# A change to a kernel

A Trainium2 kernel in raw Bass. Each change is traced through the code before it is run; then its result is given, and at the end why.

## The inputs

From the reference program:

~~~python
kernel_name = 'mk_perceiver_d2_seqx_r4_8c0ce6'
~~~

The reference program's inputs, by name, type and shape:

~~~text
x: float32 [2, 256, 256]
ctx_1024: float32 [2, 4096, 256]
mask_1x1xSxS2_ik1: int32 [1, 1, 256, 4096]
L0_xattn_wq: float32 [256, 256]
L0_xattn_wk: float32 [256, 256]
L0_xattn_wv: float32 [256, 256]
L0_xattn_wo: float32 [256, 256]
L0_xattn_rel_bias: float32 [32, 16]
L0_attn_W_in: float32 [256, 1024]
L0_attn_conv_w: float32 [512, 1, 4]
L0_attn_conv_b: float32 [512]
L0_attn_W_x: float32 [512, 33]
L0_attn_A_log: float32 [512, 16]
L0_attn_D_param: float32 [512]
L0_attn_W_out: float32 [512, 256]
L0_ffn_W_r: float32 [256, 256]
L0_ffn_W_k: float32 [256, 256]
L0_ffn_W_v: float32 [256, 256]
L0_ffn_mu_r: float32 [256]
L0_ffn_mu_k: float32 [256]
L1_xattn_Wq: float32 [256, 256]
L1_xattn_bq: float32 [256]
L1_xattn_Wk: float32 [256, 256]
L1_xattn_bk: float32 [256]
L1_xattn_Wv: float32 [256, 256]
L1_xattn_bv: float32 [256]
L1_xattn_Wo: float32 [256, 256]
L1_xattn_bo: float32 [256]
L1_attn_time_decay: float32 [256]
L1_attn_time_first: float32 [256]
L1_attn_key_w: float32 [256, 256]
L1_attn_value_w: float32 [256, 256]
L1_attn_recep_w: float32 [256, 256]
L1_attn_out_w: float32 [256, 256]
L1_ffn_w_gate: float32 [1024, 256]
L1_ffn_w_up: float32 [1024, 256]
L1_ffn_w_down: float32 [256, 1024]
~~~

## The kernel

This version passes the check below. Parts that the changes do not touch are left out, as marked.

~~~python
from contextlib import ExitStack
import numpy as np
import concourse.bass as bass
from concourse import mybir
F32 = mybir.dt.float32
BF16 = mybir.dt.bfloat16
I32 = mybir.dt.int32
ALU = mybir.AluOpType
ACT = mybir.ActivationFunctionType
AX = mybir.AxisListType
B, T, D = 2, 256, 256
S = 4096
H, DH = 16, 16
R = B * T
RT = R // 128
KC = D // 128
CH = 512
NCH = B * S // CH
HG = 4
NG = H // HG
NT = S // 128
QT = NT // 4
VW = DH + 1
ROWS = 6 * DH
KROWS = ROWS + 3
DI = 512
DC = DI // 128
NS = 16
NB = 32
TW = 512
RW = 384
VEC = 640
FI = 1024
FC = FI // 128
MASKED = -1e20
LOWEST = -3.0e38
ROUND = 12582912.0
EPS = 1e-5
UNITS = 2 * HG * (S // CH)
SPREAD = 28
def units_before(i):
    return min(UNITS, -(-UNITS * i // SPREAD))
def unit(u):
    q, r = divmod(u, UNITS // 4)
    hh, r = divmod(r, 4)
    tt, c2 = divmod(r, 2)
    return q, hh, tt, 2 * q + c2
def build(nc, A, out):
    ctx = ExitStack()
    with ctx:
        def sb(name, shape, dt):
            return ctx.enter_context(nc.sbuf_tensor(name, shape, dt))
        sems = {}
        def sem(name):
            if name not in sems:
                sems[name] = ctx.enter_context(nc.semaphore(name))
            return sems[name]
        k_dram = [nc.dram_tensor(f"k_parts{L}", (H, 3 * DH, B * S), BF16, kind="Internal").ap() for L in range(2)]
        v_dram = [nc.dram_tensor(f"v_ones{L}", (NG, 128, B * NT * HG * VW), F32, kind="Internal").ap() for L in range(2)]
        q_dram = [nc.dram_tensor(f"q_parts{L}", (3, H * DH, R), BF16, kind="Internal").ap() for L in range(2)]
        bias_dram = nc.dram_tensor("bias_parts", (H, 3, 2 * VEC), BF16, kind="Internal").ap()
        x = sb("x", [128, RT, D], F32)
        xn = sb("xn", [128, RT, D], F32)
        xnT = sb("xnT", [128, KC, R], F32)
        wo_pad = sb("wo_pad", [128, NG, D], F32)
        identf = sb("identf", [128, 128], F32)
        identb = sb("identb", [128, 128], BF16)
        flipb = sb("flipb", [128, 128], BF16)
        zsel = sb("zsel", [128, HG], F32)
        onesf = sb("onesf", [128, 128], F32)
        bcself = sb("bcself", [96, 32], F32)
        bcsel = sb("bcsel", [96, 32], BF16)
        stats = sb("stats", [128, RT, 6], F32)
        mv = sb("mv", [128, RT, 2], F32)
        vare = sb("vare", [128, RT], F32)
        nhalf = sb("nhalf", [128, RT], F32)
        rstd = sb("rstd", [128, RT], F32)
        mx = sb("mx", [128, 8, 8], F32)
        mneg = sb("mneg", [128, 8], F32)
        mres = sb("mres", [128, 8], F32)
        mparts = sb("mparts", [128, 3, 8], BF16)
        zr = sb("zr", [128, 64], F32)
        cols = sb("cols", [128, 64], F32)
        fsc = sb("fsc", [128, 48], F32)
        acoef = sb("acoef", [128, DC * NS], F32)
        Kz = [sb(f"Kz{b}", [128, HG, S], BF16) for b in range(B)]
        Tz = sb("Tz", [128, H * 3 * TW], BF16)
        Vz = sb("Vz", [128, B, NT * HG * VW], F32)
        Qz = sb("Qz", [128, H * R], BF16)
        Pz = sb("Pz", [128, 8960], F32)
        OT = sb("OT", [128, NG, R], F32)
        PS = ctx.enter_context(nc.psum_tensor("PS", [128, 8, 512], F32))
        K0, K1 = (Kz[b][:, :, :].rearrange("p h s -> p (h s)").bitcast(F32) for b in range(B))
        Vf = Vz[:, :, :].rearrange("p a b -> p (a b)")
        Qf = Qz[:, :].bitcast(F32)
        OTf = OT[:, :, :].rearrange("p g r -> p (g r)")
        junk = Pz[:, 8192:8960].bitcast(BF16).rearrange("p (a n) -> p a n", a=3)
        def probs(i):
            return Pz[:, 1024 * (i % 4):1024 * (i % 4) + 1024]
        def ctxb(s):
            return Pz[:, 1024 * s:1024 * s + 1024].rearrange("p (k s) -> p k s", k=KC)
        def kb(s, half, part):
            o = 2048 + 1536 * s + 256 * (3 * half + part)
            return Pz[:, o:o + 256].bitcast(BF16)
        def kres(half):
            return Pz[:, 5120 + 512 * half:5632 + 512 * half]
        def vb(s):
            return Pz[:, 6144 + 1088 * s:6144 + 1088 * s + 1088].rearrange("p (g w) -> p g w", g=NG)
        def tile3(zone, o, c, n):
            return zone[:, o:o + c * n].rearrange("p (c n) -> p c n", c=c)
        wk = [tile3(Vf, 0, KC, D), tile3(K0, 0, KC, D)]
        wv = [tile3(Vf, 512, KC, D), tile3(K0, 512, KC, D)]
        wq = [tile3(Vf, 1024, KC, D), tile3(Pz, 1536, KC, D)]
        win = tile3(K0, 1536, KC, 2 * DI)
        wx = tile3(K0, 3584, DC, 2 * NS + 1)
        wout = tile3(K0, 3716, DC, D)
        wr = tile3(Pz, 0, KC, D)
        wkey = tile3(Pz, 512, KC, D)
        wval = tile3(Pz, 1024, KC, D)
        relb = Vf[0:NB, 1600:1600 + H]
        onehot = Vf[0:NB, 1664:1664 + 2 * VEC]
        bvec = OTf[0:H, 128:128 + 2 * VEC]
        bres = Vf[0:H, 2944:2944 + 2 * VEC]
        bpart = [z.bitcast(BF16) for z in (OTf[0:H, 1408:1408 + VEC], K1[0:H, 3600:3600 + VEC], bres[:, 0:VEC])]
        bias_rows = Tz[:, 0:HG * 3 * RW].rearrange("p (h n) -> p h n", n=RW)
        bias_cols = Tz[:, HG * 3 * RW:HG * 3 * (RW + TW)].rearrange("p (h n) -> p h n", n=TW)
        qf = [tile3(K1, 0, 2, R), tile3(Pz, 2048, 2, R)]
        qr = [tile3(K1, 1024, 2, R), tile3(Pz, 3072, 2, R)]
        qpart = [[tile3(z, o + 512 * a, 2, R // 2).bitcast(BF16) for a in range(3)] for z, o in ((K1, 2048), (Qf, 0))]
        bo_row = Pz[:, 8640:8896]
        maskall = Tz[:, 0:4 * S]
        masks = Tz[:, 0:2 * S].rearrange("p (t s) -> p t s", t=2)
        maskTs = Tz[:, 2 * S:4 * S].rearrange("p (i t) -> p i t", i=NT)
        gateq = Tz[:, 4 * S:4 * S + KC * FI].rearrange("p (k n) -> p k n", k=KC)
        upq = Tz[:, 4 * S + KC * FI:4 * S + 2 * KC * FI].rearrange("p (k n) -> p k n", k=KC)
        downq = Tz[:, 4 * S + 2 * KC * FI:4 * S + 2 * KC * FI + FC * D].rearrange("p (k n) -> p k n", k=FC)
        maski = [K0[:, 6400:7424].bitcast(I32), K1[:, 7168:8192].bitcast(I32)]
        XW = T + 3
        xin = K1[:, 0:DC * B * XW].rearrange("p (m b t) -> p m b t", m=DC, b=B)
        xc = tile3(K1, 2072, DC, R)
        uu = tile3(K1, 4120, DC, R)
        dt = K1[:, 6168:6680]
        abar = [tile3(Vf, 0, DC, R), tile3(K1, 0, DC, R)]
        dbx = [tile3(Vf, 2048, DC, R), tile3(K1, 2072, DC, R)]
        res = tile3(Qf, 0, DC, R)
        Bc = [Qf[:, 2048:2560], Qf[:, 3072:3584]]
        Cc = [Qf[:, 2560:3072], Qf[:, 3584:4096]]
        tmp = Qf[:, 3072:3584]
        tmp2 = Qf[:, 3584:4096]
        hc = tile3(OTf, 0, DC, R)
        bcp = Tz[0:96, 24064:24576]
        bt32 = Pz[0:32, 8320:8576].bitcast(BF16)
        yg = tile3(K1, 0, DC, R)
        xcd = hc
        ysum = [PS[:, m_, :] for m_ in range(2)] + \
            [Tz[:, 4 * S + 1024 * m_:4 * S + 1024 * m_ + 1024].bitcast(F32) for m_ in range(2)]
        xr = tile3(Vf, 0, KC, R)
        xk = tile3(Vf, 1024, KC, R)
        rg = tile3(Vf, 2048, RT, D)
        ka = tile3(Qf, 0, KC, R)
        kq = tile3(Qf, 1024, KC, R)
        gated = tile3(Qf, 2048, RT, D)
        CB, CD, CW = 0, 4, 8
        CMR, CMK, CNR, CNK = 24, 26, 28, 30
        CBQ, CBK, CBV = 32, 34, 36
        CTD, CTF, CDP = 40, 42, 44
        def col(c):
            return cols[:, c:c + 1]
        block = ctx.enter_context(nc.Block())
        chain = [0]
        def mark(i_):
            chain[0] += 1
            i_.then_inc(sem("dve_chain"), 1)
        def settle(e):
            e.wait_ge(sem("dve_chain"), chain[0])
        def link(e, i_):
            mark(i_)
            settle(e)
        def kv_load(e, L, i, s):
            e.dma_start(ctxb(s), A["ctxT"][bass.ds(2 * i + s, 1)].rearrange("o p k s -> (o p) k s")).then_inc(sem(f"kv_ctx{s}"), 16)
        def kv_load_ahead(e, L, i, s):
            e.wait_ge(sem("kv_vps"), 2 * (2 * i + s + NCH * L + 1))
            kv_load(e, L, i + 1, s)
        def kv_store(e, L, i, s):
            c = 2 * i + s
            for half in range(2):
                e.wait_ge(sem(f"kv_lo{half}"), c + NCH * L + 2)
                for part in range(3):
                    dst = k_dram[L].rearrange("h (a d) s -> h a d s", a=3)[8 * half:8 * half + 8, part, :, bass.ds(c * CH, CH)]
                    e.dma_start(dst, kb(s, half, part)).then_inc(sem(f"kv_kstored{s}"), 16)
            e.wait_ge(sem("kv_vcopied"), 4 * (c + NCH * L) + 6)
            w = 4 * HG * VW
            e.dma_start(v_dram[L].rearrange("g p w -> p g w")[:, :, bass.ds(c * w, w)], vb(s))\
                .then_inc(sem(f"kv_vstored{s}"), 16)
        def kv_pe(e, L, i, s, between=None):
            c = 2 * i + s + NCH * L
            e.wait_ge(sem(f"kv_ctx{s}"), 16 * (i + NCH // 2 * L + 1))
            for half in range(2):
                e.wait_ge(sem(f"kv_res{half}"), c + 1)
# ... lines 200 to 214 left out
        def kv_value_tile(s, half, st):
            t = 2 * half + st
            to = vb(s).rearrange("p g (t h w) -> p g t h w", t=4, w=VW)[:, :, t, :, 0:DH]
            return to, PS[:, 6, st * D:st * D + D].rearrange("p (g h d) -> p g h d", g=NG, d=DH)
        def kv_act(e, L, i, s):
            c = 2 * i + s + NCH * L
            e.wait_ge(sem(f"kv_kstored{s}"), 96 * (i + NCH // 2 * L + 1))
            for half in range(2):
                e.wait_ge(sem(f"kv_kps{half}"), c + 1)
                e.activation(kb(s, half, 0), PS[:, 4 + half, :], ACT.Identity,
                             bias=col(CBK + half) if L else 0.0).then_inc(sem(f"kv_hi{half}"), 1)
                if half == 0:
                    e.wait_ge(sem(f"kv_vstored{s}"), 16 * (i + NCH // 2 * L + 1))
                    e.wait_ge(sem("kv_vps"), 2 * c + 1)
                    for st in range(2):
# ... lines 230 to 234 left out
        def kv_dve(e, L, i, s, between=None):
            c = 2 * i + s + NCH * L
            for half in range(2):
                if between and half == 0:
                    between(0)
                e.wait_ge(sem(f"kv_hi{half}"), c + 1)
# ... lines 241 to 250 left out
                if half == 1:
                    e.wait_ge(sem(f"kv_vstored{s}"), 16 * (i + NCH // 2 * L + 1))
                    e.wait_ge(sem("kv_vps"), 2 * c + 2)
                    for st in range(2):
# ... lines 255 to 258 left out
        def kv_pool(e, L, i, s):
            c = 2 * i + s + NCH * L
            for half in range(2):
                e.wait_ge(sem(f"kv_mid{half}"), c + 1)
                e.tensor_tensor(kb(s, half, 2), kres(half), kb(s, half, 1), ALU.subtract)\
                    .then_inc(sem(f"kv_lo{half}"), 1)
        def kv_begin(e, L):
            for s in range(2):
                v = vb(s).rearrange("p g (t w) -> p g t w", w=VW)
                for g in range(NG):
                    e.memset(v[:, g, :, DH:VW], 1.0).then_inc(sem("kv_ones"), 1)
            e.wait_ge(sem("kv_ones"), 2 * NG * (L + 1))
        def kv_credits(e):
            for half in range(2):
                e.sem_inc(sem(f"kv_res{half}"), 1)
                e.sem_inc(sem(f"kv_lo{half}"), 1)
            e.sem_inc(sem("kv_vcopied"), 2)
            for s in range(2):
                e.sem_inc(sem(f"kv_kstored{s}"), 96)
                e.sem_inc(sem(f"kv_vstored{s}"), 16)
        def ln_dve(e, k, transposed=True):
            for r in range(RT):
                mark(e.bn_stats(stats[:, r, :], x[:, r, :]))
            settle(e)
            for r in range(RT):
                mark(e.bn_aggr(mv[:, r, :], stats[:, r, :]))
            settle(e)
            e.tensor_scalar(vare[:, :], mv[:, :, 1], EPS, None, ALU.add).then_inc(sem("ln_var"), 1)
            e.wait_ge(sem("ln_rstd"), k + 1)
            for r in range(RT):
                e.tensor_scalar(xn[:, r, :], x[:, r, :], mv[:, r, 0:1], rstd[:, r:r + 1], ALU.subtract, ALU.mult)\
                    .then_inc(sem("ln_norm"), 1)
            if transposed:
                e.wait_ge(sem("ln_tps"), 2 * k + 2)
                e.tensor_copy(xnT[:, 1, :], PS[:, 1, :]).then_inc(sem("ln_T"), 1)
        def ln_pool(e, k):
            e.wait_ge(sem("ln_var"), k + 1)
            e.tensor_tensor(rstd[:, :], vare[:, :], nhalf[:, :], ALU.pow).then_inc(sem("ln_rstd"), 1)
        def ln_pe(e, k):
            for c in range(KC):
                for r in range(RT):
                    e.wait_ge(sem("ln_norm"), RT * k + r + 1)
                    m = e.transpose(PS[:, c, r * 128:r * 128 + 128], xn[:, r, c * 128:c * 128 + 128], identf[:, :])
                m.then_inc(sem("ln_tps"), 1)
        def ln_act(e, k):
            e.wait_ge(sem("ln_tps"), 2 * k + 1)
            e.activation(xnT[:, 0, :], PS[:, 0, :], ACT.Identity).then_inc(sem("ln_T"), 1)
        def q_pe(e, L, k):
            e.wait_ge(sem("ln_T"), 2 * (k + 1))
            e.wait_ge(sem(f"ld_wq{L}"), 16)
            for half in range(2):
                for c in range(KC):
                    m = e.matmul(PS[:, 2 + half, :], wq[L][:, c, half * 128:half * 128 + 128], xnT[:, c, :],
                                 start=(c == 0), stop=(c == KC - 1))
                m.then_inc(sem("q_ps"), 1)
        def q_dve(e, L):
            for half in range(2):
                e.wait_ge(sem("q_ps"), 2 * L + half + 1)
                if L == 0:
                    mark(e.tensor_copy(qf[L][:, half, :], PS[:, 2 + half, :]))
                else:
                    mark(e.tensor_scalar(qf[L][:, half, :], PS[:, 2 + half, :], col(CBQ + half), float(DH) ** -0.5,
                                         ALU.add, ALU.mult))
            settle(e)
            e.tensor_copy(qpart[L][0], qf[L]).then_inc(sem("q_part"), 1)
            e.wait_ge(sem("q_part"), 3 * L + 1)
            link(e, e.tensor_tensor(qr[L], qf[L], qpart[L][0], ALU.subtract))
            e.tensor_copy(qpart[L][1], qr[L]).then_inc(sem("q_part"), 1)
            e.wait_ge(sem("q_part"), 3 * L + 2)
            e.tensor_tensor(qpart[L][2], qr[L], qpart[L][1], ALU.subtract).then_inc(sem("q_part"), 1)
        def q_store(e, L):
            for part in range(3):
                e.wait_ge(sem("q_part"), 3 * L + part + 1)
                e.dma_start(q_dram[L][part].rearrange("(h p) r -> p h r", h=2), qpart[L][part])\
                    .then_inc(sem("q_stored"), 16)
        def q_load(e, L):
            e.wait_ge(sem("q_stored"), 3 * 16 * (L + 1))
            for rows, part in enumerate([0, 0, 0, 1, 1, 2]):
                e.dma_start(Qz[DH * rows:DH * rows + DH, :].rearrange("p (h r) -> p h r", h=H),
                            q_dram[L][part].rearrange("(h d) r -> d h r", d=DH)).then_inc(sem("q_loaded"), 16)
        UBANK = (4, 5, 7)
        def at_group(g, scale, more=0):
            return g[0] * scale + (g[1] * scale + more)
        def at_step(L, g, b, scale, more=0):
            return at_group(g, 2 * scale, (2 * NG * L + b) * scale + more)
        def at_load_keys(e, L, g, b, q):
            w = S // 4
            for rows in (3 * DH, 2 * DH, DH):
                r0 = {3: 0, 2: 3, 1: 5}[rows // DH] * DH
                src = k_dram[L][bass.ds(at_group(g, HG), HG), 0:rows, b * S + q * w:b * S + q * w + w]
                e.dma_start(Kz[b][r0:r0 + rows, :, q * w:q * w + w], src.rearrange("h r s -> r h s"))\
                    .then_inc(sem(f"at_k{b}{q}"), 16)
        def at_load_values(e, L, g, b, q):
            w = QT * HG * VW
            o = b * NT * HG * VW + q * w
            src = v_dram[L][bass.ds(at_group(g, 1), 1), :, o:o + w].rearrange("g p w -> (g p) w")
            e.dma_start(Vz[:, b, q * w:q * w + w], src).then_inc(sem(f"at_v{b}{q}"), 16)
        def at_load(e, L, g, b):
            for q in range(4):
                e.wait_ge(sem("at_pv"), at_step(L, g, b, NT, QT * (q + 1) + 4 - 2 * NT))
                at_load_keys(e, L, g, b, q)
                at_load_values(e, L, g, b, q)
        def at_pe_unit(e, L, g, b, u, banks=UBANK):
            q, hh, tt, c = unit(u)
            if u % (UNITS // 4) == 0:
                e.wait_ge(sem(f"at_k{b}{q}"), at_group(g, 48, 48 * (NG * L + 1)))
            bank = banks[u % 3]
            e.wait_ge(sem("at_seen"), at_step(L, g, b, UNITS, u + 1))
            bias = L == 0 and c == 0
            m = e.matmul(PS[:, bank, :], Qz[0:ROWS, bass.ds(at_group(g, 4 * R, hh * R + b * T + tt * 128), 128)],
                         Kz[b][0:ROWS, hh, c * CH:c * CH + CH], start=True, stop=not bias, skip_group_check=bias)
            if bias:
                if b == 0 and u == 0:
                    e.wait_ge(sem("bias_rows"), at_group(g, 16, 16))
                w = (2 + tt) * 128
                for part in range(3):
                    m = e.matmul(PS[:, bank, 0:w], flipb[:, :], bias_rows[:, hh * 3 + part, RW - w:RW],
                                 start=False, stop=(part == 2), skip_group_check=True)
            m.then_inc(sem("at_unit"), 1)
        def at_pe_rows(e, L, g, b):
            e.wait_ge(sem("at_mparts"), at_step(L, g, b, 1, 1))
            for hh in range(HG):
                p0 = 96 - 32 * (hh // 2)
                for tt in range(2):
                    o = (hh % 2) * T + tt * 128
                    m = e.matmul(PS[p0:p0 + 3, 4, o:o + 128], mparts[:, :, 2 * hh + tt], identb[:, :],
                                 start=True, stop=True)
            m.then_inc(sem("at_rows"), 1)
        def at_pe_scores(e, L, g, b, i):
            if L == 0 and b == 0 and i == 0:
                e.wait_ge(sem("bias_cols"), at_group(g, 16, 16))
            if i == 0:
                e.wait_ge(sem("at_qrows"), at_step(L, g, b, 2, 2))
            e.wait_ge(sem("at_exp"), at_step(L, g, b, NT, i + 1))
            for hh in range(HG):
                bank = 2 * (i % 2) + hh // 2
                o = (hh % 2) * T
                if L == 1 and (hh == 0 or hh == 2 and i < 2):
                    e.matmul(PS[:, bank, :].rearrange("p (h t) -> p h t", h=2), identb[:, :],
                             maskTs[:, i:i + 1, :].broadcast_to([128, 2, T]), start=True, stop=False,
                             skip_group_check=True)
                elif L == 1 and hh == 2:
                    e.wait_ge(sem("at_masked"), at_step(0, g, b, NT - 2, i - 1))
                q = Qz[0:KROWS, bass.ds(at_group(g, 4 * R, hh * R + b * T), T)]
                bias = L == 0 and i < 3
                m = e.matmul(PS[:, bank, o:o + T], Kz[b][0:KROWS, hh, i * 128:i * 128 + 128], q,
                             start=(L == 0), stop=not bias, skip_group_check=True)
                if bias:
                    near = 128 if i == 2 else 0
                    for part in range(3):
                        c = 256 - 128 * i
                        m = e.matmul(PS[:, bank, o + near:o + T], flipb[:, :], bias_cols[:, hh * 3 + part, c + near:c + T],
                                     start=False, stop=(part == 2), skip_group_check=True)
            m.then_inc(sem("at_scores"), 1)
        def at_pe_values(e, L, g, b, i):
            if i == 0:
                e.wait_ge(sem("at_ocopied"), at_step(L, g, b, 1, 2))
            if i % QT == 0:
                e.wait_ge(sem(f"at_v{b}{i // QT}"), at_group(g, 16, 16 * (NG * L + 1)))
            e.wait_ge(sem("at_exp"), at_step(L, g, b, NT, i + 3))
            for hh in range(HG):
                o = (i * HG + hh) * VW
                m = e.matmul(PS[32 * hh:32 * hh + VW, 6, 0:T], Vz[:, b, o:o + VW],
                             probs(i)[:, hh * T:hh * T + T], start=(i == 0), stop=(i == NT - 1),
                             skip_group_check=True)
            m.then_inc(sem("at_pv"), 1)
        def at_pe_step(e, L, cur, nxt):
            for i in range(NT):
                if nxt and i == NT - 2:
                    at_pe_rows(e, L, *nxt)
                if i + 1 < NT:
                    at_pe_scores(e, L, *cur, i + 1)
                elif nxt:
                    at_pe_scores(e, L, *nxt, 0)
                if nxt:
                    for u in range(units_before(i), units_before(i + 1)):
                        at_pe_unit(e, L, *nxt, u)
                at_pe_values(e, L, *cur, i)
        def at_dve_unit(e, L, g, b, u, banks=UBANK):
            q, hh, tt, c = unit(u)
            ps = PS[:, banks[u % 3], :]
            e.wait_ge(sem("at_unit"), at_step(L, g, b, UNITS, u + 1))
            to = mx[:, 2 * hh + tt, c:c + 1]
            if L == 0:
                e.tensor_reduce(to, ps, AX.X, ALU.max).then_inc(sem("at_seen"), 1)
            else:
                e.sem_inc(sem("at_turn"), 1)
                e.tensor_tensor_reduce(junk[:, u % 3, :], ps, masks[:, tt, c * CH:c * CH + CH], 1.0, LOWEST,
                                       ALU.add, ALU.max, to).then_inc(sem("at_seen"), 1)
        def at_dve_units(e, L, g, b):
            for u in range(UNITS):
                at_dve_unit(e, L, g, b, u)
            at_dve_top(e, L, g, b)
        def at_dve_top(e, L, g, b):
            e.wait_ge(sem("at_seen"), at_step(L, g, b, UNITS, UNITS + 3))
            e.tensor_reduce(mneg[:, :], mx[:, :, :], AX.X, ALU.max, negate=True).then_inc(sem("at_top"), 1)
            e.wait_ge(sem("at_top"), at_step(L, g, b, 4, 1))
            e.tensor_copy(mparts[:, 0, :], mneg[:, :]).then_inc(sem("at_top"), 1)
            e.wait_ge(sem("at_top"), at_step(L, g, b, 4, 2))
            e.tensor_tensor(mres[:, :], mneg[:, :], mparts[:, 0, :], ALU.subtract).then_inc(sem("at_top"), 1)
            e.wait_ge(sem("at_top"), at_step(L, g, b, 4, 3))
            e.tensor_copy(mparts[:, 1, :], mres[:, :]).then_inc(sem("at_top"), 1)
            e.wait_ge(sem("at_top"), at_step(L, g, b, 4, 4))
            e.tensor_tensor(mparts[:, 2, :], mres[:, :], mparts[:, 1, :], ALU.subtract)\
                .then_inc(sem("at_mparts"), 1)
        def at_act_rows(e, L, g, b):
            e.wait_ge(sem("at_rows"), at_step(L, g, b, 1, 1))
            for k in range(2):
                p0 = 96 - 32 * k
                to = Qz[96:99, bass.ds(at_group(g, 4 * R, 2 * k * R), 2 * R)].rearrange("p (h r) -> p h r", h=2)
                e.activation(to[:, :, b * T:b * T + T], PS[p0:p0 + 3, 4, :].rearrange("p (h t) -> p h t", h=2),
                             ACT.Identity).then_inc(sem("at_qrows"), 1)
        def at_act_out(e, L, g, b):
            e.wait_ge(sem("at_pv"), at_step(L, g, b, NT, NT + 4))
            if L == 1:
                e.wait_ge(sem("wq_done"), 1)
            e.activation(OTf[:, bass.ds(at_group(g, R, b * T), T)], PS[:, 6, 0:T], ACT.Identity)\
                .then_inc(sem("at_ocopied"), 1)
        def at_act_step(e, L, cur, nxt, before):
            for i in range(NT):
                e.wait_ge(sem("at_scores"), at_step(L, *cur, NT, i + 1))
                e.wait_ge(sem("at_pv"), at_step(L, *cur, NT, i + 1))
                e.activation(probs(i), PS[:, 2 * (i % 2):2 * (i % 2) + 2, :].rearrange("p a n -> p (a n)"), ACT.Exp)\
                    .then_inc(sem("at_exp"), 1)
                if L == 1 and i + 2 < NT:
                    e.wait_ge(sem("at_exp"), at_step(L, *cur, NT, i + 3))
                    e.activation(PS[:, 2 * (i % 2) + 1, :].rearrange("p (h t) -> p h t", h=2),
                                 maskTs[:, i + 2:i + 3, :].broadcast_to([128, 2, T]), ACT.Identity)\
                        .then_inc(sem("at_masked"), 1)
                if i == 0 and before:
                    at_act_out(e, L, *before)
                if i == NT // 2 and L == 1 and not nxt:
                    tm_act_decay(e)
                if i == NT - 2 and nxt:
                    at_act_rows(e, L, *nxt)
        def at_begin(e):
            e.sem_inc(sem("at_seen"), 3)
            e.sem_inc(sem("at_exp"), 2)
            e.sem_inc(sem("at_pv"), 4)
            e.sem_inc(sem("at_ocopied"), 2)
        def bias_table(g, more, width):
            of = bias_dram[bass.ds(at_group(g, HG), HG)]
            return bass.AP(of.tensor, of.offset + more, [[1, 128], [2 * VEC, 3 * HG], [1, width]])
        def bias_load_rows(e, g, first=False):
            if not first:
                e.wait_ge(sem("at_seen"), at_step(0, (g[0], g[1] - 1), 1, UNITS, UNITS // 4 + 3))
            e.dma_start(bias_rows, bias_table(g, VEC + 1, RW)).then_inc(sem("bias_rows"), 16)
        def bias_load_cols(e, g, first=False):
            if not first:
                e.wait_ge(sem("at_scores"), at_step(0, (g[0], g[1] - 1), 1, NT, 3))
            e.dma_start(bias_cols, bias_table(g, 0, TW)).then_inc(sem("bias_cols"), 16)
        def at_load_all(e, L):
            with e.Fori(1, NG) as g:
                if L == 0:
                    bias_load_rows(e, (g, 0))
                at_load(e, L, (g, 0), 0)
                if L == 0:
                    bias_load_cols(e, (g, 0))
                at_load(e, L, (g, 0), 1)
        def at_pe(e, L):
            e.wait_ge(sem("q_loaded"), 6 * 16 * (L + 1))
            if L == 1:
                for u in range(UNITS):
                    at_pe_unit(e, L, (0, 0), 0, u)
            at_pe_rows(e, L, (0, 0), 0)
            e.wait_ge(sem("at_ones"), B * HG * (L + 1))
            at_pe_scores(e, L, (0, 0), 0, 0)
            with e.Fori(0, NG - 1) as g:
                at_pe_step(e, L, ((g, 0), 0), ((g, 0), 1))
                at_pe_step(e, L, ((g, 0), 1), ((g, 1), 0))
            last = (0, NG - 1)
            at_pe_step(e, L, (last, 0), (last, 1))
            at_pe_step(e, L, (last, 1), None)
        def at_dve(e, L):
            if L == 0:
                at_dve_top(e, L, (0, 0), 0)
                at_dve_units(e, L, (0, 0), 1)
            with e.Fori(1 - L, NG) as g:
                at_dve_units(e, L, (g, 0), 0)
                at_dve_units(e, L, (g, 0), 1)
        EARLY = (0, 1, 2)
        def early_units(do, e, i, s, cuts):
            def between(place):
                for k in range(*cuts[place:place + 2]):
                    do(e, 0, (0, 0), 0, UNITS // 4 * (i - 4) + 8 * s + k, EARLY)
            return between
        def at_act_ones(e, b, hh):
            e.activation(Kz[b][ROWS:KROWS, hh, :], onesf[ROWS:KROWS, 0:1].broadcast_to([3, S]), ACT.Identity)\
                .then_inc(sem("at_ones"), 1)
        def at_act(e, L):
            if L == 1:
                e.wait_ge(sem("rows_proj"), PROJ["ssm"] + RT)
                e.wait_ge(sem("mask_done"), 16)
                for hh in range(HG):
                    for b in range(B):
                        at_act_ones(e, b, hh)
            at_act_rows(e, L, (0, 0), 0)
            at_act_step(e, L, ((0, 0), 0), ((0, 0), 1), None)
            with e.Fori(1, NG) as g:
                at_act_step(e, L, ((g, -1), 1), ((g, 0), 0), ((g, -1), 0))
                at_act_step(e, L, ((g, 0), 0), ((g, 0), 1), ((g, -1), 1))
            last = (0, NG - 1)
            at_act_step(e, L, (last, 1), None, (last, 0))
            at_act_out(e, L, last, 1)
        zwide = Qf[:, 0:64 * 32]
        def fin_pe(e, L):
            e.wait_ge(sem("at_ocopied"), 2 * NG * (L + 1) + 2)
            e.wait_ge(sem("ld_small"), 16 * 7)
            for g in range(NG):
                for r in range(RT):
                    o = (g * RT + r) * HG
                    m = e.matmul(PS[:, 0, o:o + HG], OT[:, g, r * 128:r * 128 + 128], zsel[:, :], start=True, stop=True)
            m.then_inc(sem("fin_z"), 1)
            e.wait_ge(sem("fin_zwide"), L + 1)
            for g in range(NG):
                for r in range(RT):
                    o = (g * RT + r) * 128
                    m = e.matmul(PS[:, 1 + g, r * 128:r * 128 + 128], zwide[:, o:o + 128], identf[:, :], start=True, stop=True)
                m.then_inc(sem("fin_zb"), 1)
            e.wait_ge(sem("fin_o"), NG * (L + 1))
            e.wait_ge(sem(f"ld_wo{L}"), 64)
            for r in range(RT):
                for g in range(NG):
                    m = e.matmul(PS[:, 5 + 2 * (r // 2), (r % 2) * D:(r % 2) * D + D], OT[:, g, r * 128:r * 128 + 128],
                                 wo_pad[:, g, :], start=(g == 0), stop=(g == NG - 1))
                m.then_inc(sem("fin_proj"), 1)
        def fin_dve(e, L):
            e.wait_ge(sem("fin_z"), L + 1)
            link(e, e.reciprocal(zr[:, :], PS[:, 0, 0:64]))
            e.tensor_copy(zwide.rearrange("p (a m) -> p a m", m=32), zr[:, :].unsqueeze(2).broadcast_to([128, 64, 32]))\
                .then_inc(sem("fin_zwide"), 1)
            for g in range(NG):
                e.wait_ge(sem("fin_zb"), NG * L + g + 1)
                i_ = e.tensor_tensor(OT[:, g, :], OT[:, g, :], PS[:, 1 + g, :], ALU.mult)
                if L == 0:
                    i_.then_inc(sem("fin_o"), 1)
                else:
                    link(e, i_)
                    e.tensor_scalar(OT[:, g, :], OT[:, g, :], col(CBV + g), None, ALU.add).then_inc(sem("fin_o"), 1)
            for rr in range(RT // 2):
                e.wait_ge(sem("fin_proj"), RT * L + 2 * rr + 2)
                xx = x[:, 2 * rr:2 * rr + 2, :]
                mark(e.tensor_tensor(xx, xx, PS[:, 5 + 2 * rr, :].rearrange("p (r d) -> p r d", r=2), ALU.add))
            settle(e)
        PROJ = {"ssm": 0, "mix": RT, "tm": 2 * RT}
        def proj_pe(e, lhs, w, n):
            for r in range(RT):
                for m_ in range(n):
                    m = e.matmul(PS[:, 2 + r // 2, (r % 2) * D:(r % 2) * D + D], lhs(m_, r), w[:, m_, :],
                                 start=(m_ == 0), stop=(m_ == n - 1))
                m.then_inc(sem("rows_proj"), 1)
        def proj_dve(e, name):
            for rr in range(RT // 2):
                e.wait_ge(sem("rows_proj"), PROJ[name] + 2 * rr + 2)
                xx = x[:, 2 * rr:2 * rr + 2, :]
                mark(e.tensor_tensor(xx, xx, PS[:, 2 + rr, :].rearrange("p (r d) -> p r d", r=2), ALU.add))
            settle(e)
        def ssm_slots(e, slot):
            with e.Fori(0, NS // 2 - 1) as i:
                slot(i, 0)
                slot(i, 1)
            slot(NS // 2 - 1, 0)
            slot(NS // 2 - 1, 1, more=False)
        def ssm_pe(e):
            e.wait_ge(sem("ln_T"), 4)
            e.wait_ge(sem("ld_mid"), 16 * 5)
            for m_ in range(2 * DC):
                if m_ >= 4:
                    e.wait_ge(sem("ssm_xr"), m_ - 3)
                for k in range(KC):
                    m = e.matmul(PS[:, (2 + m_) % 4, :], win[:, k, m_ * 128:m_ * 128 + 128], xnT[:, k, :],
                                 start=(k == 0), stop=(k == KC - 1))
                m.then_inc(sem("ssm_in"), 1)
            e.wait_ge(sem("ssm_xr"), 2 * DC)
            e.wait_ge(sem("ssm_xc"), DC)
            for k in range(DC):
                m = e.matmul(PS[:, 2, :], wx[:, k, 0:1].broadcast_to([128, 128]), xc[:, k, :],
                             start=(k == 0), stop=(k == DC - 1))
            m.then_inc(sem("ssm_zps"), 1)
            for k in range(DC):
                m = e.matmul(PS[0:2 * NS, 3, :], wx[:, k, 1:1 + 2 * NS], xc[:, k, :],
                             start=(k == 0), stop=(k == DC - 1))
            m.then_inc(sem("ssm_bcps"), 1)
            e.wait_ge(sem("ssm_dt"), 1)
            e.wait_ge(sem("ssm_bcp"), 3)
            e.wait_ge(sem("c_dve"), 2)
            for m_ in range(2):
                e.wait_ge(sem("ssm_xcd"), m_ + 1)
                e.matmul(PS[:, m_, :], identf[:, :], xcd[:, m_, :], start=True, stop=False,
                         skip_group_check=True).then_inc(sem(f"ssm_hfree{m_}"), 1)
            def state(n, j):
                e.wait_ge(sem("ssm_bccopied"), 2 * n + j + 1)
                e.matmul(PS[:, 7, :], bcsel[0:96, bass.ds(n + NS * j, 1)].broadcast_to([96, 128]), bcp,
                         start=True, stop=True).then_inc(sem("ssm_bc"), 1)
            def y_sum(n):
                for m_ in range(2):
                    e.wait_ge(sem(f"ssm_hc{m_}"), n + 3)
                    e.matmul(PS[:, m_, :], identf[:, :], hc[:, m_, :], start=False, stop=True,
                             skip_group_check=True).then_inc(sem(f"ssm_hfree{m_}"), 1)
            def slot(i, s, more=True):
                if more:
                    state(2 * i + s + 1, 0)
                kv_pe(e, 1, i, s)
                if more:
                    state(2 * i + s + 1, 1)
                y_sum(2 * i + s)
            state(0, 0)
            state(0, 1)
            ssm_slots(e, slot)
            e.wait_ge(sem("ssm_yg"), DC)
            proj_pe(e, lambda m_, r: yg[:, m_, r * 128:r * 128 + 128], wout, DC)
        def ssm_act(e):
            for m_ in range(2 * DC):
                e.wait_ge(sem("ssm_in"), m_ + 1)
                bank = (2 + m_) % 4
                if m_ < DC:
                    e.activation(xin[:, m_, :, 3:XW], PS[:, bank, :].rearrange("p (b t) -> p b t", b=B),
# ... lines 676 to 689 left out
            def b_exps(n, s):
                e.wait_ge(sem("ssm_bc"), 2 * n + 1)
                e.wait_ge(sem("ssm_bfree"), 4 * (n + 1))
                e.activation(Bc[s], PS[:, 7, :], ACT.Identity).then_inc(sem("ssm_bccopied"), 1)
                for m_ in range(DC):
                    e.wait_ge(sem(f"ssm_scan{m_}"), n + 1)
                    e.activation(abar[s][:, m_, :], dt, ACT.Exp, scale=acoef[:, bass.ds(n * DC + m_, 1)])\
                        .then_inc(sem(f"ssm_abar{m_}"), 1)
            def c_copy(n, s):
                e.wait_ge(sem("ssm_bc"), 2 * n + 2)
                for m_ in range(DC):
                    e.wait_ge(sem(f"ssm_hc{m_}"), n + 1)
                e.activation(Cc[s], PS[:, 7, :], ACT.Identity).then_inc(sem("ssm_bccopied"), 1)
            def slot(i, s, more=True):
                if more:
                    b_exps(2 * i + s + 1, 1 - s)
                kv_act(e, 1, i, s)
                if more:
                    c_copy(2 * i + s + 1, 1 - s)
# ... lines 709 to 720 left out
            def inputs(n, s):
                for m_ in range(DC):
                    e.wait_ge(sem("ssm_bccopied"), 2 * n + 2)
                    e.wait_ge(sem(f"ssm_hc{m_}"), n + 1)
                    e.tensor_tensor(dbx[s][:, m_, :], uu[:, m_, :], Bc[s], ALU.mult).then_inc(sem("ssm_bfree"), 1)
            def slot(i, s, more=True):
                if more:
                    inputs(2 * i + s + 1, 1 - s)
                kv_pool(e, 1, i, s)
                e.wait_ge(sem("ssm_hc3"), 2 * i + s + 3)
                e.tensor_tensor(ysum[3], ysum[3], hc[:, 3, :], ALU.add).then_inc(sem("ssm_hfree3"), 1)
# ... lines 732 to 768 left out
            def scans(n, s):
                for m_ in range(DC):
                    e.wait_ge(sem(f"ssm_abar{m_}"), n + 1)
                    e.wait_ge(sem("ssm_bfree"), 4 * (n + 2) + m_ + 1)
                    for b in range(B):
                        bt = slice(b * T, b * T + T)
                        i_ = e.tensor_tensor_scan(dbx[s][:, m_, bt], abar[s][:, m_, bt], dbx[s][:, m_, bt], 0.0,
                                                  ALU.mult, ALU.add)
                    i_.then_inc(sem(f"ssm_scan{m_}"), 1)
            def outputs(n, s):
                for m_ in range(DC):
                    e.wait_ge(sem(f"ssm_scan{m_}"), n + 3)
                    e.wait_ge(sem("ssm_bccopied"), 2 * n + 3)
                    e.wait_ge(sem(f"ssm_hfree{m_}"), n + 1)
                    e.tensor_tensor(hc[:, m_, :], dbx[s][:, m_, :], Cc[s], ALU.mult).then_inc(sem(f"ssm_hc{m_}"), 1)
            def slot(i, s, more=True):
                work = {0: scans, 1: outputs}
                kv_dve(e, 1, i, s, lambda place: work[place](2 * i + s, s) if place in work else None)
                e.wait_ge(sem("ssm_hc2"), 2 * i + s + 3)
                e.wait_ge(sem("ssm_hfree2"), 2 * i + s + 1)
                e.tensor_tensor(ysum[2], ysum[2], hc[:, 2, :], ALU.add).then_inc(sem("ssm_hfree2"), 1)
                mask_dve(e, i, s)
# ... lines 791 to 795 left out
        def mask_load(e, i, s):
            e.dma_start(maski[s], A["mask_pieces"][bass.ds(2 * i + s, 1)].rearrange("o p n -> (o p) n"))\
                .then_inc(sem(f"mask_ld{s}"), 16)
        def mask_load_ahead(e, i, s):
            e.wait_ge(sem("mask_done"), 2 * i + s + 1)
            mask_load(e, i + 1, s)
        def mask_dve(e, i, s):
            e.wait_ge(sem(f"mask_ld{s}"), 16 * (i + 1))
            e.tensor_scalar(maskall[:, bass.ds((2 * i + s) * 1024, 1024)], maski[s], 0.0, MASKED,
                            ALU.is_equal, ALU.mult).then_inc(sem("mask_done"), 1)
# ... lines 806 to 827 left out
        def mix_pe(e):
            e.wait_ge(sem("ld_mix"), 16 * 4)
            e.wait_ge(sem("mix_x"), 2 * KC)
            for m_ in range(2):
# ... lines 832 to 834 left out
                m.then_inc(sem("mix_k"), 1)
            e.wait_ge(sem("kv_res1"), 2 * NCH + 1)
            e.wait_ge(sem("ssm_bccopied"), 2 * NS + 1)
            for r in range(RT):
# ... lines 839 to 844 left out
        def mix_act(e):
            for m_ in range(2):
                e.wait_ge(sem("mix_k"), m_ + 1)
                e.activation(kq[:, m_, :], PS[:, m_, :], ACT.Relu).then_inc(sem("mix_relu"), 1)
            for rr in range(RT // 2):
                e.wait_ge(sem("mix_rps"), 2 * rr + 2)
                e.activation(rg[:, 2 * rr:2 * rr + 2, :], PS[:, (5, 7)[rr], :].rearrange("p (r d) -> p r d", r=2),
                             ACT.Sigmoid).then_inc(sem("mix_r"), 1)
# ... lines 853 to 855 left out
        AW = T + 1
# ... lines 857 to 869 left out
        def fb(t):
            return t.unsqueeze(1).broadcast_to([128, B, T])
        def v3(t):
            return t.rearrange("p (b t) -> p b t", b=B)
        def tm_dve_decay(e):
            def step(i_):
                link(e, i_)
            e.wait_ge(sem("at_pv"), NT * (4 * NG - 1) + 4)
            step(e.memset(zeros, 0.0))
            for c in range(KC):
# ... lines 880 to 897 left out
        def tm_act_decay(e):
            e.wait_ge(sem("tm_exponents"), 1)
            for t in (e1, e2, e1b, e2b):
                f = t.rearrange("p c t -> p (c t)")
                e.activation(f, f, ACT.Exp).then_inc(sem("tm_factors"), 1)
        def tm_pe(e):
            e.wait_ge(sem("ln_T"), 10)
            e.wait_ge(sem("ld_tm"), 48)
            for w, bank, name in ((wval1, 2, "tm_v"), (wrec1, 4, "tm_r")):
                for m_ in range(2):
                    for c in range(KC):
                        m = e.matmul(PS[:, bank + m_, :], w[:, c, m_ * 128:m_ * 128 + 128], xnT[:, c, :],
                                     start=(c == 0), stop=(c == KC - 1))
                    m.then_inc(sem(name), 1)
            e.wait_ge(sem("tm_w"), 2)
            proj_pe(e, lambda m_, r: t1[:, m_, r * 128:r * 128 + 128], wout1, KC)
        def tm_act(e):
            for m_ in range(2):
                e.wait_ge(sem("tm_r"), m_ + 1)
                e.activation(rs[:, m_, :], PS[:, 4 + m_, :], ACT.Sigmoid).then_inc(sem("tm_rs"), 1)
# ... lines 918 to 942 left out
        WQ = [("w_down", downq), ("w_gate", gateq), ("w_up", upq)]
        wsum, wmean, wscale = fsc[:, 0:3], fsc[:, 3:6], fsc[:, 6:9]
        def wq_load(e, j):
            e.dma_start(wst[j], A[WQ[j][0]]).then_inc(sem(f"wq_ld{j}"), 16)
        def wq_act(e):
            for j in range(3):
                e.wait_ge(sem(f"wq_ld{j}"), 16)
                to = WQ[j][1].rearrange("p k n -> p (k n)")
                e.activation(to, wst[j], ACT.Abs, accum_out=wsum[:, j:j + 1]).then_inc(sem("wq_sum"), 1)
        def wq_pool(e):
            for j in range(3):
                e.wait_ge(sem("wq_scale"), j + 1)
                w = wst[j]
                e.tensor_scalar(w, w, wscale[:, j:j + 1], ROUND, ALU.mult, ALU.add).then_inc(sem("wq_round"), 1)
                e.wait_ge(sem("wq_round"), 2 * j + 1)
                e.tensor_scalar(w, w, -ROUND, 1.0, ALU.add, ALU.mult).then_inc(sem("wq_round"), 1)
                e.wait_ge(sem("wq_round"), 2 * j + 2)
                e.tensor_scalar(WQ[j][1].rearrange("p k n -> p (k n)"), w, 1.0, -1.0, ALU.min, ALU.max)\
                    .then_inc(sem("wq_done"), 1)
        def wq_pe(e, j):
            e.wait_ge(sem("wq_sum"), j + 1)
            e.wait_ge(sem("kv_vcopied"), 8 * NCH + 2)
            e.wait_ge(sem("c_pool"), 3)
            e.matmul(PS[:, 6, 256 + j:257 + j], onesf[:, :], wsum[:, j:j + 1], start=True, stop=True)\
                .then_inc(sem("wq_ps"), 1)
        def wq_dve(e, j):
            e.wait_ge(sem("wq_ps"), 3)
            e.tensor_scalar(wmean[:, j:j + 1], PS[:, 6, 256 + j:257 + j], 1.0 / (D * FI), EPS, ALU.mult, ALU.max)\
                .then_inc(sem("dve_chain"), 1)
            chain[0] += 1
            settle(e)
            e.reciprocal(wscale[:, j:j + 1], wmean[:, j:j + 1]).then_inc(sem("wq_scale"), 1)
# ... lines 975 to 986 left out
            def step(i_):
                link(e, i_)
            def scales(v, am, rs_, iv):
                step(e.tensor_reduce(am, v, AX.X, ALU.max, apply_absolute_value=True))
                step(e.tensor_scalar(am, am, EPS, None, ALU.max))
                step(e.reciprocal(rs_, am))
                step(e.tensor_scalar(rs_, rs_, 127.0, None, ALU.mult))
                step(e.tensor_scalar(iv, am, 1.0 / 127.0, None, ALU.mult))
# ... lines 995 to 1006 left out
            def product(r):
                s = r % 2
                e.wait_ge(sem("ff_up"), r + 1)
                e.wait_ge(sem("ff_silu"), r + 1)
                e.scalar_tensor_tensor(out=hf[r], in0=PS[:, 4 * s + 2:4 * s + 4, :].rearrange("p a n -> p (a n)"),
                                       scalar=usc[:, r:r + 1], in1=hf[r], op0=ALU.mult, op1=ALU.mult)\
                    .then_inc(sem("ff_h"), 1)
            def rounded(r):
                e.wait_ge(sem("ff_h"), r + 1)
                scales(hf[r], ham, hrs, hiv)
                step(e.tensor_scalar(dsc[:, r:r + 1], hiv, wmean[:, 0:1], None, ALU.mult))
                if r >= 1:
                    e.wait_ge(sem("ff_quant"), r + 1)
                step(e.tensor_scalar(ha, hf[r], hrs, ROUND, ALU.mult, ALU.add))
                e.tensor_scalar(ha, ha, ROUND + 127.0, ROUND - 128.0, ALU.min, ALU.max).then_inc(sem("ff_clip"), 1)
# ... lines 1022 to 1033 left out
        def ff_dve_out(e, r):
            s = r % 2
            e.wait_ge(sem("ff_down"), r + 1)
            e.scalar_tensor_tensor(out=y[:, r, :], in0=PS[:, 4 * s + 1, 0:D], scalar=dsc[:, r:r + 1], in1=x[:, r, :],
                                   op0=ALU.mult, op1=ALU.add).then_inc(sem("ff_y"), 1)
# ... lines 1039 to 1046 left out
            def up(r):
                s = r % 2
                if r >= 2:
                    e.wait_ge(sem("ff_h"), r - 1)
                for w, o, name in ((gateq, 0, "ff_gate"), (upq, 2, "ff_up")):
                    for h in range(2):
                        for k in range(KC):
                            m = e.matmul(PS[:, 4 * s + o + h, :], xqT[:, k, r * 128:r * 128 + 128],
                                         w[:, k, h * 512:h * 512 + 512], start=(k == 0), stop=(k == KC - 1))
                    m.then_inc(sem(name), 1)
# ... lines 1057 to 1079 left out
            def hidden(r):
                e.wait_ge(sem("ff_clip"), r + 2)
                if r >= 2:
                    e.wait_ge(sem("ff_htps"), r - 1)
                e.activation(hq[r % 2], ha, ACT.Identity, bias=minus_round).then_inc(sem("ff_quant"), 1)
            e.wait_ge(sem("ff_scales"), 1)
            def silu(r):
                s = r % 2
                e.wait_ge(sem("ff_gate"), r + 1)
                e.activation(hf[r], PS[:, 4 * s:4 * s + 2, :].rearrange("p a n -> p (a n)"), ACT.Silu,
                             scale=gsc[:, r:r + 1]).then_inc(sem("ff_silu"), 1)
# ... lines 1091 to 1105 left out
        def _(sp):
            sp.dma_start(x[:, :, :], A["x"]).then_inc(sem("ld_x"), 16)
            kv_load(sp, 0, 0, 0)
            kv_load(sp, 0, 0, 1)
            for i in range(NCH // 2):
                if i == 2:
                    q_load(sp, 0)
# ... lines 1113 to 1115 left out
                if i >= 2:
                    for s in range(2):
                        sp.wait_ge(sem(f"kv_kstored{s}"), 96 * i)
                    at_load_keys(sp, 0, (0, 0), (i - 2) // 4, (i - 2) % 4)
                if i == 4:
                    bias_load_cols(sp, (0, 0), first=True)
                for s in range(2):
                    if i < NCH // 2 - 1:
                        kv_load_ahead(sp, 0, i, s)
                    kv_store(sp, 0, i, s)
# ... lines 1126 to 1131 left out
            for s in range(2):
                sp.wait_ge(sem(f"kv_kstored{s}"), 96 * 9)
                sp.wait_ge(sem(f"kv_vstored{s}"), 16 * 9)
            for q in range(2):
                at_load_values(sp, 0, (0, 0), 0, q)
# ... lines 1137 to 1139 left out
            at_load_all(sp, 0)
            sp.wait_ge(sem("at_pv"), NT * (2 * NG - 1) + 4)
            for name, to in (("wk1", wk[1]), ("wv1", wv[1]), ("win", win), ("wx", wx), ("wout", wout)):
                sp.dma_start(to, A[name]).then_inc(sem("ld_mid"), 16)
# ... lines 1144 to 1158 left out
            for s in range(2):
                sp.wait_ge(sem(f"kv_kstored{s}"), 96 * 17)
                sp.wait_ge(sem(f"kv_vstored{s}"), 16 * 17)
            for name, to in (("wkey", wkey), ("wr", wr), ("wval", wval), ("bo", bo_row)):
                sp.dma_start(to, A[name]).then_inc(sem("ld_mix"), 16)
# ... lines 1164 to 1177 left out
            at_load_all(sp, 1)
            sp.wait_ge(sem("at_pv"), NT * (4 * NG - 1) + 4)
            for name, to in (("tm_val", wval1), ("tm_rec", wrec1), ("tm_out", wout1)):
                sp.dma_start(to, A[name]).then_inc(sem("ld_tm"), 16)
# ... lines 1182 to 1186 left out
        def _(pool):
# ... lines 1188 to 1194 left out
            ln_pool(pool, 0)
            with pool.Fori(0, NCH // 2) as i:
                for s in range(2):
                    kv_pool(pool, 0, i, s)
# ... lines 1199 to 1246 left out
        def _(dve):
# ... lines 1248 to 1278 left out
            dve.tensor_scalar(acoef[:, :], acoef[:, :], -1.0, None, ALU.mult).then_inc(sem("c_dve"), 1)
            dve.wait_ge(sem("kv_vcopied"), 4 * NCH + 2)
            dve.memset(PS[:, 6, 0:T], 0.0).then_inc(sem("at_zero"), 1)
            at_dve(dve, 0)
# ... lines 1283 to 1293 left out
            for j in range(3):
                wq_dve(dve, j)
            dve.wait_ge(sem("kv_vcopied"), 8 * NCH + 2)
            dve.memset(PS[:, 6, 0:T], 0.0).then_inc(sem("at_zero"), 1)
            at_dve(dve, 1)
# ... lines 1299 to 1305 left out
        def _(pe):
# ... lines 1307 to 1324 left out
            for i in range(4, 8):
                for s in range(2):
                    kv_pe(pe, 0, i, s, early_units(at_pe_unit, pe, i, s, (0, 2, 4, 6, 8)))
            pe.wait_ge(sem("at_zero"), 1)
            pe.wait_ge(sem("kv_res0"), NCH + 1)
            pe.wait_ge(sem("kv_res1"), NCH + 1)
            at_pe(pe, 0)
            fin_pe(pe, 0)
# ... lines 1333 to 1347 left out
def bias_buckets():
    n = np.arange(VEC)
    rel = (3 * 128 - 1) - n
    nb = NB // 2
    exact = nb // 2
    rp = np.abs(rel)
    far = np.log(np.maximum(rp, 1).astype(np.float32) / np.float32(exact)) / np.float32(np.log(128 / exact))
    large = np.minimum(exact + (far * np.float32(nb - exact)).astype(np.int32), nb - 1)
    return (rel > 0) * nb + np.where(rp < exact, rp, large)
def kernel(**inputs):
# ... lines 1358 to 1362 left out
    def halves(w, n):
        return w.reshape(n, 128, -1).transpose(1, 0, 2)
    def column(v, n):
        return v.reshape(n, 128).T
    def padded_bv(v):
        o = _np.zeros((4, 32, NG), _np.float32)
        o[:, 0:DH, :] = v.reshape(NG, HG, DH).transpose(1, 2, 0)
        return o.reshape(128, NG)
    def heads(w):
        return w.reshape(NG, HG, DH, D).transpose(1, 2, 0, 3)
# ... lines 1373 to 1381 left out
    mask_ts = mask.reshape(2, 128, S).transpose(1, 0, 2).reshape(128, 8, 1024)
    mask_st = mask.T.reshape(NT, 128, T).transpose(1, 0, 2).reshape(128, 8, 1024)
    buckets = bias_buckets()
    onehot = (_np.concatenate([buckets, buckets[::-1]])[None, :] == _np.arange(NB)[:, None]).astype(_np.float32)
    zsel = _np.zeros((128, HG), _np.float32)
    zsel[_np.arange(HG) * 32 + DH, _np.arange(HG)] = 1.0
    arrays = {
        "x": a["x"].reshape(RT, 128, D).transpose(1, 0, 2),
        "ctxT": a["ctx_1024"].reshape(NCH, CH, KC, 128).transpose(0, 3, 2, 1),
        "mask_pieces": _np.concatenate([mask_ts, mask_st], 1).transpose(1, 0, 2),
        "cols": cols,
# ... lines 1393 to 1395 left out
        "bcsel": _np.tile(_np.eye(32, dtype=_np.float32), (3, 1)),
# ... lines 1397 to 1413 left out
    for name, v in arrays.items():
        v = _np.ascontiguousarray(v)
        given[f"in_{name}"] = v
        aps[name] = nc.dram_tensor(f"in_{name}", v.shape, _mybir.dt.from_np(v.dtype), kind="ExternalInput").ap()
    out = nc.dram_tensor("out_rows", (RT, 128, D), _mybir.dt.float32, kind="ExternalOutput").ap()
# ... lines 1419 to 1423 left out
~~~

## The check

Each version is built for the chip and then run in the instruction-level simulator with its race detector on. The run must end, and the outputs must be finite and agree with the reference within bounds. A version can fail by a data race, a semaphore race, a deadlock, NaN or inf, wrong values, a read of memory that it has not written, or a refusal by the build. The simulator fills memory that was never written with NaN and refuses most reads of bytes that still belong to an earlier tile.

## Change 1, to the kernel above

~~~diff
--- before.py
+++ after.py
@@ -37,7 +37,7 @@
 ROUND = 12582912.0
 EPS = 1e-5
 UNITS = 2 * HG * (S // CH)
-SPREAD = 28
+SPREAD = 26
 def units_before(i):
     return min(UNITS, -(-UNITS * i // SPREAD))
 def unit(u):
@@ -422,18 +422,24 @@
                              probs(i)[:, hh * T:hh * T + T], start=(i == 0), stop=(i == NT - 1),
                              skip_group_check=True)
             m.then_inc(sem("at_pv"), 1)
+        def at_pe_units(e, L, nxt, i):
+            if nxt:
+                for u in range(units_before(i), units_before(i + 1)):
+                    at_pe_unit(e, L, *nxt, u)
         def at_pe_step(e, L, cur, nxt):
-            for i in range(NT):
-                if nxt and i == NT - 2:
+            for i in range(0, NT - 2, 2):
+                for j in range(2):
+                    at_pe_scores(e, L, *cur, i + 2 + j)
+                    at_pe_units(e, L, nxt, i + j)
+                if nxt and i == NT - 4:
                     at_pe_rows(e, L, *nxt)
-                if i + 1 < NT:
-                    at_pe_scores(e, L, *cur, i + 1)
-                elif nxt:
-                    at_pe_scores(e, L, *nxt, 0)
-                if nxt:
-                    for u in range(units_before(i), units_before(i + 1)):
-                        at_pe_unit(e, L, *nxt, u)
-                at_pe_values(e, L, *cur, i)
+                for j in range(2):
+                    at_pe_values(e, L, *cur, i + j)
+            at_pe_values(e, L, *cur, NT - 2)
+            if nxt:
+                for j in range(2):
+                    at_pe_scores(e, L, *nxt, j)
+            at_pe_values(e, L, *cur, NT - 1)
         def at_dve_unit(e, L, g, b, u, banks=UBANK):
             q, hh, tt, c = unit(u)
             ps = PS[:, banks[u % 3], :]
@@ -478,6 +484,10 @@
             for i in range(NT):
                 e.wait_ge(sem("at_scores"), at_step(L, *cur, NT, i + 1))
                 e.wait_ge(sem("at_pv"), at_step(L, *cur, NT, i + 1))
+                if i == 2 and not before:
+                    for s in range(2):
+                        e.wait_ge(sem(f"kv_kstored{s}"), 96 * (NCH // 2 * (L + 1) + 1))
+                        e.wait_ge(sem(f"kv_vstored{s}"), 16 * (NCH // 2 * (L + 1) + 1))
                 e.activation(probs(i), PS[:, 2 * (i % 2):2 * (i % 2) + 2, :].rearrange("p a n -> p (a n)"), ACT.Exp)\
                     .then_inc(sem("at_exp"), 1)
                 if L == 1 and i + 2 < NT:
@@ -522,7 +532,8 @@
                     at_pe_unit(e, L, (0, 0), 0, u)
             at_pe_rows(e, L, (0, 0), 0)
             e.wait_ge(sem("at_ones"), B * HG * (L + 1))
-            at_pe_scores(e, L, (0, 0), 0, 0)
+            for j in range(2):
+                at_pe_scores(e, L, (0, 0), 0, j)
             with e.Fori(0, NG - 1) as g:
                 at_pe_step(e, L, ((g, 0), 0), ((g, 0), 1))
                 at_pe_step(e, L, ((g, 0), 1), ((g, 1), 0))
~~~

### Trace

**Step 1. The hunks in order.**
- `SPREAD` goes from 28 to 26, which alters `units_before`, the spread of 64 score units (banks 4, 5, 7; `at_unit`, `at_seen`).
- `at_pe_step` is reordered in pairs. Scores (banks 0-3) run two or three ahead of values (bank 6), and rows (bank 4) move. Semaphores: `at_scores`, `at_exp`, `at_pv`, `at_rows`, `at_qrows`.
- `at_act_step` gains waits on `kv_kstored{s}` and `kv_vstored{s}` at i == 2 when `before` is None.
- `at_pe` issues scores 0 and 1 before the first step.

**Step 2. Counts.** UNITS = 2·4·8 = 64 and NT = 32. `units_before(26)` = ceil(64·26/26) = 64. The new loop calls units for i+j = 0..29, so all 64 are issued by index 25, each once. Scores: the prologue gives 0 and 1, the loop i = 0, 2, ..., 28 gives 2..31, and the tail gives the next step's 0 and 1. Values: 0..29 in the loop, then 30 and 31. With `nxt` None the tail issues no scores. Every step still adds 32 to `at_scores` and `at_pv`, so the `at_step` formulas hold, inside the Fori as well.

**Step 3. Score banks.** Does a score overwrite a bank before its exp? `at_exp` starts with credit 2, and scores(i) waits for base + i + 1, so exp i-2 is complete; it used the same pair `2 * (i % 2)`. Prologue scores 0 and 1 need values 1 and 2, met by the credit. Next step's scores 0 needs exp 30, and scores 1 needs exp 31. Scores 1 used to follow scores 0 with nothing between them, so the prologue order is unchanged. The early units used banks 0-2, but `at_pe_rows` waits `at_mparts`, which follows every `at_seen`. Closed.

**Step 4. Does the chain stall?** First step: scores 2 needs exp 0, which needs only scores 0 and credited `at_pv` 1. Scores 3 needs exp 1. Values 0 needs exp 0 and `at_v00`. Middle, i = 14: scores 16 needs exp 14. Exp 14 needs scores 14 (issued in the previous pair) and `at_pv` 15, i.e. 11 values, so values 10, issued in trip i = 10. Exp 16 and 17 need values 12 and 13, issued in trip i = 12. End: exp 30 needs values 26 and exp 31 needs values 27, both issued in trip i = 26. Next exp 0 needs values 28 and exp 1 needs values 29, both issued before the tail. Next scores 2 then needs only next exp 0. No cycle.

**Step 5. Rows and Q rows.** In trip 28 the PE issues scores 30 and 31, then rows, waiting on `at_mparts`. All 64 units are already issued, and the DVE needs only `at_unit`, so this arrives. ACT calls `at_act_rows` after exp 30 and before exp 31. The next scores 0, after values 30, waits `at_qrows` = base + 2; values 30 needs only exp 30. Could the following step's unit 0 overwrite bank 4 while ACT reads it? Those units come after scores 0 of that step, which waited `at_qrows`. The next `at_dve_top` rewrites `mparts` only after 64 later units, which follow the rows matmuls on PE, where matmuls complete in order. Closed.

**Step 6. Bank 6.** Values(0) waits `at_ocopied`. ACT issues `at_act_out(before)` after next exp 0, waiting for all 32 old values. Values 31 of the old step is issued before the next step's first scores, so the copy can run and nothing new enters bank 6 first.

**Step 7. Layer 1 masks.** Scores(i) with i ≥ 2 accumulates onto `maskTs` put in bank `2 * (i % 2) + 1` by ACT. ACT writes it after `at_exp` shows exp i-2 complete, then increments `at_masked`; PE waits base + i - 1 at hh == 2. Scores 2 needs the first copy, made after exp 0, before exp 1 on ACT. Scores 3 needs the copy made after exp 1. Neither needs a value. The has_written bits of banks 1 and 3 were set over all 512 columns by the identity matmuls at i < 2, and no later start=True touches those banks in the step, so accumulation holds.

**Step 8. Loads against reads.** `at_load` overwrites quarter q of `Kz[b]` and `Vz` when values 8q+7 of the previous use are done. Scores 8q+7 precede that on PE, and running further ahead only strengthens this. The next step's keys are gated by the step before the current one, so units never wait on a load gated by later values. `bias_load_cols` waits for scores 0, 1 and 2 of (g-1, 1), the only ones with `i < 3`; scores 2 now comes at once and needs just exp 0. `bias_load_rows` waits on 16 units, exactly those with c == 0, so their count is unaffected by SPREAD. Closed.

**Step 9. Probs against the kv staging.** `probs(2)` is Pz 2048..3072 and `probs(3)` 3072..4096; `kb(0,...)` spans 2048..3584 and `kb(1,...)` 3584..5120. Formerly scores 2 followed values 0, whose `at_v00` load SP issued after waiting on the stores. Now scores 2 precedes values 0, so that ordering is lost. Can exp 2 overwrite bytes a store still reads? ACT now waits `96 * (NCH // 2 * (L + 1) + 1)`: with NCH = 16, 96·9 and 96·17, and 16·9 and 16·17 for values, the same totals SP waits for. These include the credits of 96 and 16. Full counts mean the DMAs have finished. SP waited `kv_lo` before each store, so the DVE and Pool accesses are covered transitively. Exp 3 follows on ACT. Only the first step passes `before` as None, so the guard is emitted once per layer, outside the Fori. The stores do not depend on exp 2, so no hang.

**Step 10. Other users of Pz 2048..4096 in layer 1.** `qf[1]` and `qr[1]` lie there. Their last DVE reader increments `q_part`; the store waits for it, `q_load` waits `q_stored`, and PE waits `q_loaded` before any score. Closed. The definition of `wst` is left out; no conflict is shown by the printed lines. Probs 0 and 1 keep their former order.

**Step 11. Tail consumers.** Loads into K0 and the tm work wait `at_pv` NT·(4·NG−1)+4, i.e. every step but the last. By then PE has issued last-step scores 0 and 1, which read `Kz[1]` and Qz, not `Kz[0]`. `fin_pe` waits for every `at_ocopied`, so all exps precede its bank 0 write.

**Step 12. Weighing.** No fault is found in the printed lines. The riskiest new access is exp 2 writing `probs(2)` over `kb(0,...)`, closed by the added `kv_kstored{s}` wait at 96·9 and 96·17. What remains is a hidden buffer in that range. The forecast is a pass.

Verdict before the run: it passes the check (chance of passing: 88 in 100).

### Result

The version passed the check. It also gave the right result on a Trainium2 chip.

## Why change 1 passed

A near version failed with a data race:

~~~text
RaceCondition: Single-core race (core 0)
WRITE(Pz) without proper synchronization with prior op READ(Pz) that updates kv_kstored0 to 784, but this WRITE only waited on kv_kstored0 >= 768. The prior op is SDMA packets on HWDGE queue of SP (qSPDynamicHW) engines 0,1,2,3,4,5,6,7 (#147 on engine 0).
Prior Instruction I-276 :  SP DMACopy wait:S[kv_lo0]>=16 out=[dt.bfloat16@k_parts0_set+7168:[[393216, 8], [8192, 16], [1, 512]]] in=[dt.bfloat16@Pz_set+4096:[[17920, 128], [1, 1], [1, 512]]] queue=qSPDynamicHW mode=Copy oob_is_err=True cce_op=AluOpType.bypass single_packet=False ant_dge_precooked=False  update:S[kv_kstored0]+=16
[cut]
~~~

From that version to this one:

~~~diff
--- before.py
+++ after.py
@@ -485,4 +485,8 @@
                 e.wait_ge(sem("at_scores"), at_step(L, *cur, NT, i + 1))
                 e.wait_ge(sem("at_pv"), at_step(L, *cur, NT, i + 1))
+                if i == 2 and not before:
+                    for s in range(2):
+                        e.wait_ge(sem(f"kv_kstored{s}"), 96 * (NCH // 2 * (L + 1) + 1))
+                        e.wait_ge(sem(f"kv_vstored{s}"), 16 * (NCH // 2 * (L + 1) + 1))
                 e.activation(probs(i), PS[:, 2 * (i % 2):2 * (i % 2) + 2, :].rearrange("p a n -> p (a n)"), ACT.Exp)\
                     .then_inc(sem("at_exp"), 1)
~~~

The riskiest place is the first attention step of a layer. The paired `at_pe_step` issues `at_pe_scores` for block 2 before `at_pe_values` for block 0. `at_pe_values` at block 0 waits on `at_v00`. In layer 0, SP starts that load only after `96 * 9` on both `kv_kstored{s}` and `16 * 9` on both `kv_vstored{s}`. In the passing kernel this order held back exp 2. The new order loses it, and `probs(2)`, Pz 2048 to 3071, lies inside `kb(0,...)`, Pz 2048 to 3583.

The message fits. I-276 reads Pz at bf16 offset 4096, which is F32 column 2048, `kb(0, 0, 0)`. Its wait `kv_lo0>=16` marks chunk 14, and it takes `kv_kstored0` from 768 to 784. The flagged write had waited only for 768, the last wait in `kv_act`: 96·8. The writer is cut from the message; it is likely ACT's exp 2.

The added guard waits for 96·(8+1) = 864, the credit of 96 plus eight chunks of six stores at 16, and for the matching 96·17 in layer 1. The rule is from the DMA part of the Trainium skill and agrees with the message: only the full semaphore count shows that a DMA is finished. Exp 3 follows on ACT, after the same guard.

The trace in hindsight. The forecast was right. Step 9 decided it: it found the lost order through `at_v00`, the overlap of `probs(2)` with `kb(0,...)`, and the totals that close it.

Step 6 is false in "Values 31 of the old step is issued before the next step's first scores". The tail issues values 30, next scores 0 and 1, then values 31. There is still no cycle: values 31 itself waits only for exp 31, and the next scores 0 and 1 ahead of it wait for neither next exp 0 nor the copy.

Step 8 is false in "waits on 16 units, exactly those with c == 0". The first 16 units have c 0 or 1; 8 have c == 0, and all 8 are among the 16.

Step 7's "Neither needs a value" holds only for values of the same step. The second copy follows exp 1, and in a later step exp 1 follows `at_act_out`, which waits for all 32 values of the old step. Values 31 is issued before the new step's scores 2, so there is no cycle.

Step 11 gives one count for two waits. The printed loads into K0 (`wk1`, `wv1`, `win`, `wx`, `wout`) wait for `NT * (2 * NG - 1) + 4`; the tm work waits for `NT * (4 * NG - 1) + 4`. Each count is every step but the last of its layer, so the conclusion stands.

Step 10 left `wst` open, its definition not being printed. The pass shows no fault from it.

To carry over. When matmuls are moved ahead of one that waited on a load, list what that load's issuer had waited for, and check that each buffer written downstream of the moved matmuls still waits for the full count of the DMAs reading it.
